# A change to a kernel

A Trainium2 kernel in raw Bass. Each change is traced through the code before it is run; then its result is given, and at the end why.

## The inputs

From the reference program:

~~~python
kernel_name = 'mk_flamingo_gated_d1_seqx_r4_268c7f'
~~~

The reference program's inputs, by name, type and shape:

~~~text
x: float32 [32, 128, 512]
ctx_2048: float32 [32, 128, 512]
g_xattn: float32 [1]
g_ffn: float32 [1]
L0_xattn_q_w: float32 [512, 512]
L0_xattn_q_b: float32 [512]
L0_xattn_k_w: float32 [512, 512]
L0_xattn_k_b: float32 [512]
L0_xattn_v_w: float32 [512, 512]
L0_xattn_v_b: float32 [512]
L0_xattn_k_img_w: float32 [512, 512]
L0_xattn_k_img_b: float32 [512]
L0_xattn_v_img_w: float32 [512, 512]
L0_xattn_v_img_b: float32 [512]
L0_xattn_o_w: float32 [512, 512]
L0_xattn_o_b: float32 [512]
L0_xattn_norm_q_w: float32 [512]
L0_xattn_norm_k_w: float32 [512]
L0_xattn_norm_k_img_w: float32 [512]
L0_ffn_gate_w: float32 [512, 8]
L0_ffn_up_w: float32 [512, 2048]
L0_ffn_down_w: float32 [2048, 512]
L0_ffn_expert_weight: float32 [512, 512]
L0_ffn_ln_gamma: float32 [512]
L0_ffn_ln_beta: float32 [512]
~~~

## The kernel

This version passes the check below. Parts that the changes do not touch are left out, as marked.

~~~python
from contextlib import ExitStack
from types import SimpleNamespace
import concourse.bass as bass
from concourse import mybir
F32 = mybir.dt.float32
F32R = mybir.dt.float32r
ALU = mybir.AluOpType
ACT = mybir.ActivationFunctionType
AX = mybir.AxisListType
P = 128
D = 512
KT = D // P
NH = 16
HD = D // NH
HG = P // HD
NG = NH // HG
EPS_LN = 1e-5
EPS_RMS = 1e-6
DMA = 16
def flamingo_layer(nc, t, out):
    NB = t["x"].shape[0]
    INTER = t["down"].shape[1] // D * P
    NI = INTER // P
    NE = t["gate"].shape[1] // KT
    GB = D // P
    NGRP = NB // GB
    x2_dram = nc.dram_tensor("x2_scratch", [NB, P, D], F32, kind="Internal").ap()
    def at_least(eng, sem, value, apart=False):
        if isinstance(value, int) and value <= 0:
            return
        eng.wait_ge(sem, value)
        if apart and not isinstance(value, int):
            eng.sem_inc(passed[eng], 1)
    with ExitStack() as whole:
        def sem(name):
            return whole.enter_context(nc.semaphore(name))
        def sb(ctx, name, shape, dt=F32):
            return ctx.enter_context(nc.sbuf_tensor(name, shape, dt))
        wide = whole.enter_context(nc.psum_tensor("wide", [P, NG, D], F32))
        bank = [wide[:, n, :] for n in range(NG)]
        bank += [whole.enter_context(nc.psum_tensor(f"bank{n}", [P, D], F32))[:, :] for n in range(NG, 8)]
        ident = sb(whole, "ident", [P, P])
# ... lines 43 to 62 stand in the diff
        dv_x2, pe_V = sem("dv_x2"), sem("pe_V")
        ff = feed_forward_start(nc, whole, t, x2_dram, bank, ident, tanh_g, powers, W, fx, fy, pe_V, at_least, mm3)
        block = whole.enter_context(nc.Block())
        with ExitStack() as ctx:
            bk = sb(ctx, "bk", [P, D])
            bq = sb(ctx, "bq", [P, D])
            bv = sb(ctx, "bv", [P, D])
            tgbo = sb(ctx, "tgbo", [P, D])
            nqk = sb(ctx, "nqk", [P, D])
            xin = [sb(ctx, f"xin{n}", [P, D]) for n in range(2)]
            cin = [sb(ctx, f"cin{n}", [P, D]) for n in range(2)]
# ... lines 74 to 80 left out
            junk_k, junk_q = sb(ctx, "junk_k", [P, D]), sb(ctx, "junk_q", [P, D])
# ... lines 82 to 84 left out
            kd = sb(ctx, "kd", [P, 2, NG, HG, P], F32R)
            prob = sb(ctx, "prob", [P, NG, HG * P])
            pT_hi, pT_lo = sb(ctx, "pT_hi", [P, NG, HG * P], F32R), sb(ctx, "pT_lo", [P, NG, HG * P], F32R)
            aT = sb(ctx, "aT", [P, NG, P])
            aT_hi, aT_lo = sb(ctx, "aT_hi", [P, NG, P], F32R), sb(ctx, "aT_lo", [P, NG, P], F32R)
            st6, mv = sb(ctx, "st6", [P, 6]), sb(ctx, "mv", [P, 2])
            var, rstd = sb(ctx, "var", [P, 1]), sb(ctx, "rstd", [P, 1])
            ssk, ssq = sb(ctx, "ssk", [P, 1]), sb(ctx, "ssq", [P, 1])
            mk, mq = sb(ctx, "mk", [P, 1]), sb(ctx, "mq", [P, 1])
            rk, rq = sb(ctx, "rk", [P, 1]), sb(ctx, "rq", [P, 1])
# ... lines 95 to 102 stand in the diff
                sem("pe_" + n) for n in ("K", "Q", "Tx", "TP", "PV", "Tk", "Tq", "S", "O"))
            dv_kb, dv_qb, dv_kf, dv_qf, dv_xT, dv_pT, dv_ah, dv_aT, dv_vb, dv_kT, dv_qT, dv_mx, dv_rr, dv_bs, dv_st, dv_xn = (
                sem("dv_" + n) for n in ("kb", "qb", "kf", "qf", "xT", "pT", "ah", "aT", "vb", "kT", "qT", "mx", "rr", "bs", "st", "xn"))
            ac_sk, ac_sq, ac_xT, ac_pT, ac_aT, ac_v, ac_kT, ac_qT, ac_c, ac_e = (
                sem("ac_" + n) for n in ("sk", "sq", "xT", "pT", "aT", "v", "kT", "qT", "c", "e"))
            po_mk, po_rk, po_mq, po_rq, po_v, po_c, po_r, po_var, po_rs, po_p = (
                sem("po_" + n) for n in ("mk", "rk", "mq", "rq", "v", "c", "r", "var", "rs", "p"))
            BK, BQ, BTK, BTX, BTQ, BV, BO = (bank[n] for n in (4, 7, 6, 7, 4, 5, 6))
            BTP = [bank[n] for n in (5, 6, 4, 5)]
            def has(b):
                return not isinstance(b, int) or 0 <= b < NB
# ... lines 114 to 117 left out
            def first(b):
                return isinstance(b, int) and b == 0
            def run(eng, slot, before=None):
# ... lines 121 to 124 left out
                with eng.Fori(0, (NB - 6) // 2) as i:
# ... lines 126 to 128 left out
                    slot(b, b % 2)
            def parity_count(b, par):
                return (b - par) // 2 * DMA + DMA if isinstance(b, int) else (b - par) * (DMA // 2) + DMA
            def cols(a, k):
                return a[:, k * P:(k + 1) * P]
            def strip(h):
# ... lines 135 to 157 stand in the diff
                    if has(b) and has(b + 3):
                        at_least(sp, dv_xn, b + 2, apart=True)
                        load(b + 3, 1 - par, t["x"], xin, ld_x)
                    if has(b) and has(b + 2):
                        at_least(sp, ac_c, b + 1, apart=True)
                        at_least(sp, po_c, b + 1, apart=True)
                        load(b + 2, par, t["ctxT"], cin, ld_c)
                    if has(b):
# ... lines 166 to 172 stand in the diff
                            sp.dma_start(kd[strip(h), :, :, h, :].bitcast(F32), kT[strip(h), :, :, :].bitcast(F32)).then_inc(kd_in, DMA)
                    if has(b - 1):
                        at_least(sp, dv_x2, b, apart=True)
                        sp.dma_start(x2_dram[b - 1], x2[1 - par][:, :]).then_inc(st_x2[1 - par], DMA)
                    if is_slot(b, NB - 3):
                        for n in range(2):
                            sp.wait_ge(st_x2[n], GB // 2 * DMA)
                        ff.load_first(sp)
# ... lines 181 to 189 stand in the diff
                    mm.then_inc(s, 1)
                def turn_x(b):
                    if has(b - 1):
                        at_least(pe, dv_qb, b)
                    at_least(pe, dv_xn, b + 1)
                    turn(xn, BTX, pe_Tx)
                def turn_probs(a, b, g):
# ... lines 197 to 205 left out
                    for h in range(HG):
                        mm = pe.transpose(cols(BTP[g], h), prob[:, g, h * P:(h + 1) * P], ident[:, :])
                    mm.then_inc(pe_TP, 1)
                def values(a, g):
# ... lines 210 to 213 left out
                    mm = mm3(pe, bank[g], [(cols(v_hi, g), cols(v_lo, g))], [(pT_hi[:, g, :], pT_lo[:, g, :])])
                    if g == NG - 1:
                        mm.then_inc(pe_PV, 1)
                def scores(b):
                    at_least(pe, dv_qT, b + 1)
                    at_least(pe, kd_in, (b + 1) * (HG * DMA))
                    for g in range(NG):
# ... lines 221 to 237 stand in the diff
                        turn_probs(a, b, 0)
                        turn_probs(a, b, 1)
# ... lines 240 to 249 stand in the diff
                        at_least(pe, dv_kf, b + 1)
                        turn(kf, BTK, pe_Tk)
                    if has(a):
                        values(a, 0)
                        turn_probs(a, b, 3)
                        if b_last:
                            ff.turn(pe, 0, 2)
                        values(a, 1)
# ... lines 258 to 264 stand in the diff
                    if b_last:
                        pe.wait_ge(dv_pT, a * NG + 3)
                        ff.upward(pe, 0, 0)
# ... lines 268 to 283 stand in the diff
                run(pe, slot, before)
            @block.vector
            def _(dve):
                def sub(dst, a, hi):
                    return dve.tensor_tensor(dst, a, hi.bitcast(F32), ALU.subtract)
                def stats(b, par):
                    at_least(dve, ld_x[par], parity_count(b, par))
                    at_least(dve, po_rs, b)
                    dve.bn_stats(st6[:, :], xin[par][:, :]).then_inc(dv_bs, 1)
                    at_least(dve, dv_xn, b)
                    at_least(dve, dv_bs, b + 1, apart=True)
                    dve.bn_aggr(mv[:, :], st6[:, :]).then_inc(dv_st, 1)
                def normalise(b, par):
                    at_least(dve, po_rs, b + 1)
                    at_least(dve, pe_Tx, b)
                    dve.tensor_scalar(xn[:, :], xin[par][:, :], mv[:, 0:1], rstd[:, 0:1], ALU.subtract, ALU.mult).then_inc(dv_xn, 1)
                def lo_xT(b):
                    at_least(dve, ac_xT, b + 1)
                    sub(xnT_lo[:, :], BTX, xnT_hi[:, :]).then_inc(dv_xT, 1)
                def lo_probs(a, g):
                    at_least(dve, ac_pT, a * NG + (g + 1))
                    sub(pT_lo[:, g, :], BTP[g], pT_hi[:, g, :]).then_inc(dv_pT, 1)
                def maxima(b, g):
                    at_least(dve, pe_S, b * NG + (g + 1))
                    at_least(dve, ac_e, b * NG + (g + 1) - NG)
                    dve.tensor_reduce(nmx[:, g * HG:(g + 1) * HG], bank[g].rearrange("p (h k) -> p h k", h=HG),
                                      AX.X, ALU.max, negate=True).then_inc(dv_mx, 1)
                def inverse(b, g):
                    at_least(dve, ac_e, b * NG + (g + 1))
# ... lines 313 to 351 stand in the diff
                        if ff_pair(b - 1) is not None:
                            ff.normalise(dve, 0, ff_pair(b - 1) + 1)
# ... lines 354 to 359 stand in the diff
                    if has(b):
                        at_least(dve, ac_kT, b + 1)
# ... lines 362 to 378 stand in the diff
                        dve.tensor_scalar(aT_hi[:, :, :], aT[:, :, :], 0.0, None, ALU.add).then_inc(dv_ah, 1)
                        at_least(dve, dv_ah, a + 1)
                        sub(aT_lo[:, :, :], aT[:, :, :], aT_hi[:, :, :]).then_inc(dv_aT, 1)
# ... lines 382 to 393 stand in the diff
                            ff.stats(dve, 0, ff_pair(b))
                        inverse(b, 1)
                    if has(a):
                        at_least(dve, po_r, a + 1)
                        if has(a - 2):
                            at_least(dve, st_x2[1 - par], parity_count(a - 2, 1 - par))
                        at_least(dve, pe_O, a + 1)
                        dve.scalar_tensor_tensor(out=x2[1 - par][:, :], in0=BO, scalar=tanh_g[:, 0:1],
                                                 in1=xres[1 - par][:, :], op0=ALU.mult, op1=ALU.add).then_inc(dv_x2, 1)
                    if has(b):
                        inverse(b, 2)
                        if has(b + 2):
                            normalise(b + 2, par)
                        if ff_pair(b) is not None:
                            ff.normalise(dve, 0, ff_pair(b))
                            ff.stats(dve, 0, ff_pair(b) + 1)
                run(dve, slot, before)
            @block.scalar
            def _(act):
                def copy(dst, src):
                    return act.activation(dst, src, ACT.Copy)
                def hi_xT(b):
                    at_least(act, pe_Tx, b + 1)
                    copy(xnT_hi[:, :], BTX).then_inc(ac_xT, 1)
                def hi_ctx(b, par):
                    at_least(act, ld_c[par], parity_count(b, par))
                    at_least(act, pe_V, b)
                    copy(cT_hi[:, :], cin[par][:, :]).then_inc(ac_c, 1)
                def hi_probs(a, g):
                    at_least(act, pe_TP, a * NG + (g + 1))
                    copy(pT_hi[:, g, :], BTP[g]).then_inc(ac_pT, 1)
                def exps(b, g):
                    at_least(act, dv_mx, b * NG + (g + 1))
                    at_least(act, dv_rr, b * NG + (g + 1) - NG)
                    for h in range(HG):
                        n = g * HG + h
# ... lines 430 to 446 stand in the diff
                    if b_last:
                        ff.hi_T(act, 0, 0)
                    if has(a):
                        hi_probs(a, 0)
                    if has(b):
                        at_least(act, dv_kb, b + 1)
                        at_least(act, po_mk, b)
                        act.activation(junk_k[:, :], kb[:, :], ACT.Square, accum_out=ssk[:, :]).then_inc(ac_sk, 1)
# ... lines 455 to 458 left out
                        hi_probs(a, 2)
                    if b_last:
                        act.wait_ge(pe_V, NB)
                        ff.piece_hi(act, 0)
                    if has(b):
# ... lines 464 to 478 stand in the diff
                        at_least(act, dv_aT, a)
                    for h in range(HG):
                        if h == 2 and has(b):
                            at_least(act, pe_Tq, b + 1)
                            copy(qT_hi[:, :], BTQ).then_inc(ac_qT, 1)
                        if has(a):
                            i = copy(aT[strip(h), :, :], wide[strip(h), :, h * P:(h + 1) * P])
                    if has(a):
# ... lines 487 to 498 stand in the diff
                def power(r, m, got, count, s):
                    at_least(pool, got, count)
                    pool.tensor_tensor(r[:, :], m[:, :], powers[:, 0:1], ALU.pow).then_inc(s, 1)
                def inv_rms(b, ss, m, r, got, s_m, s_r, scale):
                    at_least(pool, got, b + 1, apart=True)
                    pool.tensor_scalar(m[:, :], ss[:, :], scale / D, scale * EPS_RMS, ALU.mult, ALU.add).then_inc(s_m, 1)
                    power(r, m, s_m, b + 1, s_r)
                def lo_ctx(b, par):
                    at_least(pool, ac_c, b + 1)
                    pool.tensor_tensor(cT_lo[:, :], cin[par][:, :], cT_hi[:, :].bitcast(F32), ALU.subtract).then_inc(po_c, 1)
                def inv_std(b):
                    at_least(pool, dv_xn, b)
                    at_least(pool, dv_st, b + 1, apart=True)
                    pool.tensor_scalar(var[:, :], mv[:, 1:2], EPS_LN, None, ALU.add).then_inc(po_var, 1)
                    power(rstd, var, po_var, b + 1, po_rs)
                def divide(b, g):
                    at_least(pool, dv_rr, b * NG + (g + 1))
                    p = prob[:, g, :].rearrange("p (h k) -> p h k", h=HG)
                    r = rr[:, g * HG:(g + 1) * HG].unsqueeze(2).broadcast_to([P, HG, P])
# ... lines 518 to 527 stand in the diff
                        inv_rms(b, ssk, mk, rk, ac_sk, po_mk, po_rk, 1.0)
                    if has(a):
                        divide(a, 3)
# ... lines 531 to 540 stand in the diff
                        divide(b, 0)
                        if has(b + 2):
                            inv_std(b + 2)
                        if ff_pair(b) is not None:
                            ff.inv_std(pool, 0, ff_pair(b))
                        divide(b, 1)
                        divide(b, 2)
                        if ff_pair(b) is not None:
                            ff.inv_std(pool, 0, ff_pair(b) + 1)
                run(pool, slot, before)
        with ExitStack() as ctx:
            feed_forward(nc, ctx, block, ff, t, out, x2_dram, bank, ident, tanh_g, powers, dv_x2, st_x2, at_least, mm3)
def feed_forward_start(nc, whole, t, x2_dram, bank, ident, tanh_g, powers, W, fx, fy, pe_V, at_least, mm3):
    NB = t["x"].shape[0]
    NI = t["down"].shape[1] // D
    NE = t["gate"].shape[1] // KT
    GB = D // P
    def sb(name, shape, dt=F32):
        return whole.enter_context(nc.sbuf_tensor(name, shape, dt))
    def sem(name):
        return whole.enter_context(nc.semaphore(name))
    gamma, beta = sb("gamma", [P, D]), sb("beta", [P, D])
    ga_hi, ga_lo = sb("ga_hi", [P, KT * NE], F32R), sb("ga_lo", [P, KT * NE], F32R)
    ga_raw = sb("ga_raw", [P, KT * NE])
# ... lines 565 to 568 left out
    xT_hi, xT_lo = W["wk"]
    ex_hi, ex_lo = W["wo"]
    up = [(W["wq"][0][:, n, :], W["wq"][1][:, n, :]) for n in range(KT)]
    down = [(W["wv"][0][:, n, :], W["wv"][1][:, n, :]) for n in range(KT)]
    xn = [fx[:, n, :] for n in range(GB)]
    y = [fy[:, n, :] for n in range(GB)]
# ... lines 575 to 578 left out
    ld_s = [sem(f"ld_s{n}") for n in range(nstage)]
    fh, fl, fcst, ld_g, ga_split = (sem("f_" + n) for n in ("hi", "lo", "consts", "ld_g", "ga_split"))
    ld_x = [sem(f"fld_x{n}") for n in range(GB)]
    ld_r, st_o = ([sem(f"f{s}{n}") for n in range(GB)] for s in ("ld_r", "st_o"))
    pe_T, pe_G, pe_TG, pe_U, pe_D, pe_E = (sem("fpe_" + n) for n in ("T", "G", "TG", "U", "D", "E"))
    ac_T, ac_G, ac_r, ac_h, ac_m = (sem("fac_" + n) for n in ("T", "G", "r", "h", "m"))
    dv_T, dv_bs, dv_st, dv_xn, dv_top, dv_s, dv_h, dv_l, dv_y, dv_yb, dv_ys, dv_a, dv_o = (
        sem("fdv_" + n) for n in ("T", "bs", "st", "xn", "top", "s", "h", "l", "y", "yb", "ys", "a", "o"))
    po_var, po_rs, po_r, po_yv, po_ys = (sem("fpo_" + n) for n in ("var", "rs", "r", "yv", "ys"))
    pieces = []
    place = {}
    def piece(kind, n):
        place[kind, n] = len(pieces)
        tiles = KT if kind == "ex" else NI
        pieces.append((t[kind].rearrange("p (i n) -> p i n", i=tiles)[:, n, :], kind, n))
    for i in range(NI):
        piece("up", i)
        piece("down", i)
        if NI - KT - 2 <= i < NI - 2:
            piece("ex", i - (NI - KT - 2))
# ... lines 599 to 603 left out
    def load_x(sp, g, j):
        sp.dma_start(xn[j], x2_dram[g * GB + j]).then_inc(ld_x[j], DMA)
    def load_piece(sp, n):
        if n >= nstage:
            sp.wait_ge(fl, n - nstage + 1)
        sp.dma_start(stage[n % nstage], pieces[n][0]).then_inc(ld_s[n % nstage], DMA)
    def load_first(sp):
# ... lines 611 to 614 left out
        sp.dma_start(ga_raw[:, :], t["gate"]).then_inc(ld_g, DMA)
        for src, dst in (("gamma", gamma), ("beta", beta)):
            sp.dma_start(dst[:, :], t[src].broadcast_to([P, D])).then_inc(ld_g, DMA)
    def turn(pe, g, j):
        at_least(pe, dv_xn, g * GB + (j + 1))
        if isinstance(g, int) and g == 0:
            dst = bank[7]
            at_least(pe, dv_T, j)
        else:
            dst = bank[7 - j % 2 * 2]
# ... lines 625 to 628 left out
        for k in range(KT):
            mm = pe.transpose(dst[:, k * P:(k + 1) * P], xn[j][:, k * P:(k + 1) * P], ident[:, :])
        mm.then_inc(pe_T, 1)
    def turned(g, j):
        b = bank[7] if isinstance(g, int) and g == 0 else bank[7 - j % 2 * 2]
        return b.rearrange("p (k n) -> p k n", k=KT)
    def upward(pe, g, i):
# ... lines 636 to 643 left out
        mm3(pe, bank[4 + i % 2], [tuple(w[:, k * P:(k + 1) * P] for w in up[i]) for k in range(KT)],
            [(xT_hi[:, k, :], xT_lo[:, k, :]) for k in range(KT)]).then_inc(pe_U, 1)
# ... lines 646 to 648 left out
    def piece_hi(act, n):
        act.wait_ge(ld_s[n % nstage], (n // nstage + 1) * DMA)
        act.activation(parts(n)[0], stage[n % nstage], ACT.Copy).then_inc(fh, 1)
    def stats(dve, g, j):
        at_least(dve, ld_x[j], g * DMA + DMA)
        dve.bn_stats(st6[:, :], xn[j]).then_inc(dv_bs, 1)
        at_least(dve, po_rs, g * GB + j)
        at_least(dve, dv_xn, g * GB + j)
        at_least(dve, dv_bs, g * GB + (j + 1), apart=True)
        dve.bn_aggr(mv[:, :], st6[:, :]).then_inc(dv_st, 1)
    def normalise(dve, g, j):
        at_least(dve, po_rs, g * GB + (j + 1))
        dve.tensor_scalar(xn[j], xn[j], mv[:, 0:1], rstd[:, 0:1], ALU.subtract, ALU.mult).then_inc(dv_xn, 1)
# ... lines 662 to 665 left out
    def piece_lo(dve, n):
        hi, lo = parts(n)
        dve.wait_ge(fh, n + 1)
        dve.tensor_tensor(lo, stage[n % nstage], hi.bitcast(F32), ALU.subtract).then_inc(fl, 1)
    def prepare(dve):
        dve.wait_ge(ld_g, 3 * DMA)
        dve.tensor_scalar(gamma[:, :], gamma[:, :], tanh_g[:, 1:2], None, ALU.mult).then_inc(fcst, 1)
        dve.tensor_scalar(beta[:, :], beta[:, :], tanh_g[:, 1:2], None, ALU.mult).then_inc(fcst, 1)
# ... lines 674 to 678 left out
    def inv_std(pool, g, j):
        at_least(pool, dv_xn, g * GB + j)
        at_least(pool, dv_st, g * GB + (j + 1), apart=True)
        pool.tensor_scalar(var[:, :], mv[:, 1:2], EPS_LN, None, ALU.add).then_inc(po_var, 1)
        at_least(pool, po_var, g * GB + (j + 1))
        pool.tensor_tensor(rstd[:, :], var[:, :], powers[:, 0:1], ALU.pow).then_inc(po_rs, 1)
    return SimpleNamespace(**{n: v for n, v in locals().items() if n not in ("nc", "whole", "piece", "sb", "sem")})
def feed_forward(nc, ctx, block, ff, t, out, x2_dram, bank, ident, tanh_g, powers, dv_x2, st_x2, at_least, mm3):
    NB, NI, NE, GB = ff.NB, ff.NI, ff.NE, ff.GB
    NGRP = NB // GB
    def sb(name, shape, dt=F32):
        return ctx.enter_context(nc.sbuf_tensor(name, shape, dt))
    for name, w in (("up", ff.up), ("down", ff.down)):
        hi, lo = (sb(f"{name}_{part}", [P, NI - KT, D], F32R) for part in ("hi", "lo"))
        w += [(hi[:, n, :], lo[:, n, :]) for n in range(NI - KT)]
# ... lines 694 to 697 left out
    def run(eng, group, before=None, after=None):
# ... lines 699 to 701 left out
        with eng.Fori(1, NGRP - 1) as i:
# ... lines 703 to 711 left out
    first_new = ff.place["up", KT]
    def freed(eng):
        eng.wait_ge(dv_x2, NB)
        for n in range(2):
            eng.wait_ge(st_x2[n], NB // 2 * DMA)
    @block.sync
    def _(sp):
        def before():
            freed(sp)
            for n in range(GB):
                sp.sem_inc(ff.st_o[n], DMA)
# ... lines 723 to 729 left out
        def group(g):
            first, last = (static(g) and g == n for n in (0, NGRP - 1))
            for j in range(GB):
                if not first and not last:
# ... lines 734 to 736 left out
        def finish(g):
            for j in range(GB):
                at_least(sp, ff.st_o[j], g * DMA + DMA, apart=True)
                sp.dma_start(res[j][:, :], x2_dram[g * GB + j]).then_inc(ff.ld_r[j], DMA)
            for j in range(GB):
                at_least(sp, ff.dv_o, g * GB + (j + 1), apart=True)
                sp.dma_start(out[g * GB + j], res[j][:, :]).then_inc(ff.st_o[j], DMA)
        def after():
            finish(NGRP - 1)
            for j in range(GB):
                sp.wait_ge(ff.st_o[j], (NGRP + 1) * DMA)
        run(sp, group, before, after)
    @block.tensor
    def _(pe):
        def gate(g):
            at_least(pe, ff.ac_m, g * GB - 1)
            mm3(pe, ff.BG[0:NE, :], [(ff.ga_hi[:, k * NE:(k + 1) * NE], ff.ga_lo[:, k * NE:(k + 1) * NE]) for k in range(KT)],
                [(ff.xT_hi[:, k, :], ff.xT_lo[:, k, :]) for k in range(KT)]).then_inc(ff.pe_G, 1)
        def downward(g, i):
# ... lines 756 to 758 left out
            for j in range(GB):
# ... lines 760 to 762 left out
                mm = mm3(pe, bank[j], [(ff.hT_hi[i % 2][:, c], ff.hT_lo[i % 2][:, c])],
                         [ff.down[i]], first=i == 0, last=i == NI - 1)
            mm.then_inc(ff.pe_D, 1)
        def expert(g, j):
            if static(g) and g == 0 and j == 0:
                pe.wait_ge(ff.fl, ff.have("ex", KT - 1))
# ... lines 769 to 775 left out
            mm3(pe, ff.BE[j], [(ff.xT_hi[:, k, c], ff.xT_lo[:, k, c]) for k in range(KT)],
                [(ff.ex_hi[:, k, :], ff.ex_lo[:, k, :]) for k in range(KT)]).then_inc(ff.pe_E, 1)
        def group(g):
            last = static(g) and g == NGRP - 1
            first = static(g) and g == 0
            if not first:
                ff.upward(pe, g, 0)
                gate(g)
            for i in range(1, NI):
                ff.upward(pe, g, i)
                if i == 1:
                    if first:
# ... lines 788 to 791 left out
                    for j in range(GB):
                        mm = pe.transpose(ff.BTG[:, j * NE:(j + 1) * NE], ff.lg[0:NE, j * P:(j + 1) * P], ident[0:NE, 0:NE])
                    mm.then_inc(ff.pe_TG, 1)
                downward(g, i - 1)
            for j in range(GB):
                expert(g, j)
                if not last:
# ... lines 799 to 801 left out
            if not last:
# ... lines 803 to 805 left out
    def _(act):
        def copy(dst, src):
            return act.activation(dst, src, ACT.Copy)
        def before():
            act.wait_ge(ff.ld_g, 3 * DMA)
            copy(ff.ga_hi[:, :], ff.ga_raw[:, :]).then_inc(ff.ga_split, 1)
            for n in range(1, ff.nstage):
                ff.piece_hi(act, n)
        def tile_hi(g, i):
# ... lines 815 to 819 left out
            copy(ff.hT_hi[i % 2][:, :], ff.hid[:, :]).then_inc(ff.ac_h, 1)
# ... lines 821 to 827 left out
        def group(g):
            last = static(g) and g == NGRP - 1
            for i in range(NI):
                tile_hi(g, i)
                if i == 0:
                    at_least(act, ff.pe_G, g + 1)
                    copy(ff.lg[:, :], ff.BG[0:NE, :]).then_inc(ff.ac_G, 1)
# ... lines 835 to 838 left out
            for j in range(GB):
                weigh(g, j)
                if not last:
# ... lines 842 to 844 left out
    def _(dve):
        def hidden(g, i):
# ... lines 847 to 849 left out
            dve.tensor_tensor(ff.hid[:, :], ff.relu[:, :], ff.relu[:, :], ALU.mult).then_inc(ff.dv_h, 1)
# ... lines 851 to 869 left out
        def result(g, j):
            at_least(dve, ff.dv_ys, g * GB + (j + 1))
            dve.scalar_tensor_tensor(out=ff.y[j][:, :], in0=ff.y[j][:, :], scalar=ymv[:, j, 0:1], in1=ff.gamma[:, :],
                                     op0=ALU.subtract, op1=ALU.mult).then_inc(ff.dv_a, 1)
# ... lines 874 to 876 left out
            dve.scalar_tensor_tensor(out=res[j][:, :], in0=ff.y[j][:, :], scalar=yrstd[:, j:j + 1], in1=res[j][:, :],
                                     op0=ALU.mult, op1=ALU.add).then_inc(ff.dv_o, 1)
        def group(g):
            last = static(g) and g == NGRP - 1
            for i in range(NI):
# ... lines 882 to 893 left out
                if not last and i >= NI - 2 * GB:
                    (ff.normalise if i % 2 else ff.stats)(dve, g + 1, (i - (NI - 2 * GB)) // 2)
            if not last:
                for j in range(GB):
                    ff.lo_T(dve, g + 1, j)
            for j in range(GB):
                add(g, j)
                if last:
# ... lines 902 to 905 left out
    def _(pool):
# ... lines 907 to 911 left out
        def residual(g, j):
            at_least(pool, ff.ld_r[j], g * DMA + DMA)
# ... lines 914 to 917 left out
        def group(g):
            last = static(g) and g == NGRP - 1
            if not (static(g) and g == 0):
                finish(g - 1)
            if not last:
                for j in range(GB):
                    ff.inv_std(pool, g + 1, j)
# ... lines 925 to 931 left out
def kernel(**inputs):
# ... lines 933 to 942 left out
    arrays = {
        "x": f("x"),
        "ctxT": ctxt.transpose(0, 2, 1).reshape(nb, KT, P, P).transpose(0, 2, 1, 3).reshape(nb, P, KT * P),
        "ident": np.eye(P, dtype=np.float32),
        "g_xattn": f("g_xattn").reshape(1, 1),
        "g_ffn": f("g_ffn").reshape(1, 1),
        "wq": rows_on_partitions(f("L0_xattn_q_w").T),
        "wk": rows_on_partitions(f("L0_xattn_k_img_w").T),
        "wv": rows_on_partitions(f("L0_xattn_v_img_w").T),
        "wo": rows_on_partitions(f("L0_xattn_o_w").T),
        "bq": f("L0_xattn_q_b").reshape(1, D),
        "bk": f("L0_xattn_k_img_b").reshape(1, D),
        "bv": f("L0_xattn_v_img_b").reshape(1, D),
        "bo": f("L0_xattn_o_b").reshape(1, D),
        "nq": f("L0_xattn_norm_q_w").reshape(1, D),
        "nk": f("L0_xattn_norm_k_img_w").reshape(1, D),
        "gate": rows_on_partitions(f("L0_ffn_gate_w")),
        "up": up.reshape(KT, P, -1, P).transpose(1, 2, 0, 3).reshape(P, -1),
# ... lines 961 to 972 left out
~~~

## The check

Each version is built for the chip and then run in the instruction-level simulator with its race detector on. The run must end, and the outputs must be finite and agree with the reference within bounds. A version can fail by a data race, a semaphore race, a deadlock, NaN or inf, wrong values, a read of memory that it has not written, or a refusal by the build. The simulator fills memory that was never written with NaN and refuses most reads of bytes that still belong to an earlier tile.

## Change 1, to the kernel above

~~~diff
--- before.py
+++ after.py
@@ -43,20 +43,21 @@
         gains = sb(whole, "gains", [P, 2])
         tanh_g = sb(whole, "tanh_g", [P, 2])
         powers = sb(whole, "powers", [P, 1])
-        s_const = sem("constants_loaded")
-        n_const = DMA * 3
+        s_ident, s_gains = sem("ident_loaded"), sem("gains_loaded")
         passed = {e: sem(f"passed_{n}") for n, e in enumerate((nc.sync, nc.tensor, nc.vector, nc.gpsimd))}
         s_tanh = sem("tanh_done")
         s_pow = sem("powers_set")
-        def mm3(eng, dst, stat, mov, first=True, last=True):
+        def mm3(eng, dst, stat, mov, first=True, last=True, ready=None):
             n = len(stat)
             for k, ((ah, al), (bh, bl)) in enumerate(zip(stat, mov)):
+                if ready:
+                    ready(k)
                 eng.matmul(dst, ah, bh, start=first and k == 0, stop=False)
                 eng.matmul(dst, ah, bl, start=False, stop=False)
                 mm = eng.matmul(dst, al, bh, start=False, stop=last and k == n - 1)
             return mm
-        W = {n: (sb(whole, n + "_hi", [P, KT, D], F32R), sb(whole, n + "_lo", [P, KT, D], F32R))
-             for n in ("wk", "wq", "wv", "wo")}
+        WN = ("wk", "wq", "wv", "wo")
+        W = {n: (sb(whole, n + "_hi", [P, KT, D], F32R), sb(whole, n + "_lo", [P, KT, D], F32R)) for n in WN}
         fx = sb(whole, "fx", [P, GB, D])
         fy = sb(whole, "fy", [P, GB, D])
         st_x2 = [sem(f"st_x2_{n}") for n in range(2)]
@@ -95,8 +96,9 @@
             nmx = sb(ctx, "nmx", [P, NH])
             rs = sb(ctx, "rs", [P, NH])
             rr = sb(ctx, "rr", [P, NH])
-            w_stage = [prob[:, :, :], fx[:, :, :]]
-            ld_w, ld_b = [sem(f"ld_w{n}") for n in range(4)], sem("ld_b")
+            w_stage = [prob, fx, fy, fx]
+            ld_w = [[sem(f"ld_w{n}{k}") for k in range(KT)] for n in range(4)]
+            ld_bk, ld_bq, ld_bv, ld_bo, ld_n = (sem("ld_" + n) for n in ("bk", "bq", "bv", "bo", "norms"))
             ld_x, ld_c, ld_r = ([sem(f"{s}{n}") for n in range(2)] for s in ("ld_x", "ld_c", "ld_r"))
             wh, wl, cst, kdz, kd_in = sem("weights_hi"), sem("weights_lo"), sem("row_consts"), sem("kd_zero"), sem("kd_in")
             pe_K, pe_Q, pe_Tx, pe_TP, pe_PV, pe_Tk, pe_Tq, pe_S, pe_O = (
@@ -135,23 +137,33 @@
                 return slice(h * HD, (h + 1) * HD)
             @block.sync
             def _(sp):
+                def weight(n):
+                    w = t[WN[n]].rearrange("p (k n) -> p k n", k=KT)
+                    for k in range(KT):
+                        sp.dma_start(w_stage[n][:, k, :], w[:, k, :]).then_inc(ld_w[n][k], DMA)
+                def row(dst, src, s):
+                    sp.dma_start(dst[:, :], t[src].broadcast_to([P, D])).then_inc(s, DMA)
                 def load(b, par, src, dst, s):
                     sp.dma_start(dst[par][:, :], src[b]).then_inc(s[par], DMA)
                 def before():
-                    sp.dma_start(ident[:, :], t["ident"]).then_inc(s_const, DMA)
+                    load(0, 0, t["x"], xin, ld_x)
+                    sp.dma_start(ident[:, :], t["ident"]).then_inc(s_ident, DMA)
+                    load(0, 0, t["ctxT"], cin, ld_c)
+                    weight(0)
+                    row(bk, "bk", ld_bk)
+                    weight(1)
+                    row(nqk, "nq", ld_n)
+                    row(junk_q, "nk", ld_n)
+                    row(bq, "bq", ld_bq)
+                    load(1, 1, t["x"], xin, ld_x)
+                    weight(2)
+                    row(bv, "bv", ld_bv)
+                    load(1, 1, t["ctxT"], cin, ld_c)
                     for n in range(2):
-                        sp.dma_start(gains[:, n:n + 1], t[("g_xattn", "g_ffn")[n]].broadcast_to([P, 1])).then_inc(s_const, DMA)
-                    load(0, 0, t["x"], xin, ld_x)
-                    load(0, 0, t["ctxT"], cin, ld_c)
-                    for n, name in enumerate(("wk", "wq", "wv", "wo")):
-                        if n >= 2:
-                            sp.wait_ge(wl, n - 1)
-                        sp.dma_start(w_stage[n % 2], t[name].rearrange("p (k n) -> p k n", k=KT)).then_inc(ld_w[n], DMA)
-                        if n == 1:
-                            for dst, src in ((bk, "bk"), (bq, "bq"), (bv, "bv"), (tgbo, "bo"), (nqk, "nq"), (junk_k, "nk")):
-                                sp.dma_start(dst[:, :], t[src].broadcast_to([P, D])).then_inc(ld_b, DMA)
-                            load(1, 1, t["x"], xin, ld_x)
-                            load(1, 1, t["ctxT"], cin, ld_c)
+                        sp.dma_start(gains[:, n:n + 1], t[("g_xattn", "g_ffn")[n]].broadcast_to([P, 1])).then_inc(s_gains, DMA)
+                    row(tgbo, "bo", ld_bo)
+                    sp.wait_ge(wl, 2 * KT)
+                    weight(3)
                     sp.wait_ge(dv_xn, 1)
                     load(2, 0, t["x"], xin, ld_x)
                 def slot(b, par):
@@ -166,7 +178,7 @@
                         at_least(sp, dv_x2, b - 1, apart=True)
                         load(b, par, t["x"], xres, ld_r)
                         if first(b):
-                            sp.wait_ge(kdz, 1)
+                            sp.wait_ge(kdz, 2)
                         at_least(sp, ac_kT, b + 1, apart=True)
                         at_least(sp, dv_kT, b + 1, apart=True)
                         for h in range(HG):
@@ -181,9 +193,11 @@
                 run(sp, slot, before)
             @block.tensor
             def _(pe):
-                wk, wq, wv, wo = ([(h[:, k, :], l[:, k, :]) for k in range(KT)] for h, l in (W[n] for n in ("wk", "wq", "wv", "wo")))
+                wk, wq, wv, wo = ([(h[:, k, :], l[:, k, :]) for k in range(KT)] for h, l in (W[n] for n in WN))
                 cT = [(cols(cT_hi, k), cols(cT_lo, k)) for k in range(KT)]
                 xT = [(cols(xnT_hi, k), cols(xnT_lo, k)) for k in range(KT)]
+                def split_weight(b, n):
+                    return (lambda k: pe.wait_ge(wl, n * KT + k + 1)) if first(b) else None
                 def turn(src, dst, s):
                     for k in range(KT):
                         mm = pe.transpose(cols(dst, k), cols(src, k), ident[:, :])
@@ -221,17 +235,15 @@
                         mm3(pe, bank[g], [(cols(qT_hi, g), cols(qT_lo, g))],
                             [tuple(kd[:, n, g, :, :].rearrange("p h k -> p (h k)") for n in range(2))]).then_inc(pe_S, 1)
                 def before():
-                    pe.wait_ge(s_const, n_const)
+                    pe.wait_ge(s_ident, DMA)
                     turn_x(0)
                 def slot(b, par):
                     a = b - 1
                     b_last = is_slot(b, NB)
                     if has(b):
-                        if first(b):
-                            pe.wait_ge(wl, 1)
                         at_least(pe, po_c, b + 1)
                         at_least(pe, dv_qT, b)
-                        mm3(pe, BK, cT, wk).then_inc(pe_K, 1)
+                        mm3(pe, BK, cT, wk, ready=split_weight(b, 0)).then_inc(pe_K, 1)
                     if b_last:
                         ff.turn(pe, 0, 0)
                     if has(a):
@@ -240,10 +252,8 @@
                     if b_last:
                         ff.turn(pe, 0, 1)
                     if has(b):
-                        if first(b):
-                            pe.wait_ge(wl, 2)
                         at_least(pe, dv_xT, b + 1)
-                        mm3(pe, BQ, xT, wq).then_inc(pe_Q, 1)
+                        mm3(pe, BQ, xT, wq, ready=split_weight(b, 1)).then_inc(pe_Q, 1)
                     if has(a):
                         turn_probs(a, b, 2)
                     if has(b):
@@ -258,7 +268,7 @@
                         values(a, 2)
                         if b_last:
                             ff.turn(pe, 0, 3)
-                    if has(b + 1):
+                    if has(b + 1) and not first(b):
                         turn_x(b + 1)
                     if has(a):
                         values(a, 3)
@@ -268,16 +278,16 @@
                     if has(b):
                         at_least(pe, dv_qf, b + 1)
                         turn(qf, BTQ, pe_Tq)
-                        if first(b):
-                            pe.wait_ge(wl, 3)
-                        mm3(pe, BV, cT, wv).then_inc(pe_V, 1)
+                        mm3(pe, BV, cT, wv, ready=split_weight(b, 2)).then_inc(pe_V, 1)
                     if has(a):
                         at_least(pe, ac_aT, a + 1)
                     if has(b):
                         scores(b)
+                    if first(b):
+                        turn_x(1)
                     if has(a):
                         if first(a):
-                            pe.wait_ge(wl, 4)
+                            pe.wait_ge(wl, 4 * KT)
                         at_least(pe, dv_aT, a + 1)
                         at_least(pe, dv_kT, b + 1 if has(b) else b)
                         mm3(pe, BO, [(aT_hi[:, g, :], aT_lo[:, g, :]) for g in range(NG)], wo).then_inc(pe_O, 1)
@@ -313,39 +323,47 @@
                     at_least(dve, po_p, b * NG + (g + 1) - NG)
                     hs = slice(g * HG, (g + 1) * HG)
                     dve.reciprocal(rr[:, hs], rs[:, hs]).then_inc(dv_rr, 1)
+                def weight_lo(n, k):
+                    hi, lo = W[WN[n]]
+                    dve.wait_ge(wh, n * KT + k + 1)
+                    sub(lo[:, k, :], w_stage[n][:, k, :], hi[:, k, :]).then_inc(wl, 1)
                 def before():
+                    dve.memset(kd[:, 0, :, :, :].bitcast(mybir.dt.uint32), 0).then_inc(kdz, 1)
                     stats(0, 0)
-                    dve.memset(kd[:, :, :, :, :].bitcast(mybir.dt.uint32), 0).then_inc(kdz, 1)
                     normalise(0, 0)
-                    for n, name in enumerate(("wk", "wq", "wv", "wo")):
-                        dve.wait_ge(wh, n + 1)
-                        sub(W[name][1][:, :, :], w_stage[n % 2], W[name][0][:, :, :]).then_inc(wl, 1)
-                        if n == 0:
-                            lo_xT(0)
-                        if n == 1:
-                            dve.wait_ge(ld_b, 6 * DMA)
-                            dve.tensor_tensor(nqk[:, :], nqk[:, :], junk_k[:, :], ALU.mult).then_inc(cst, 1)
-                            dve.wait_ge(s_tanh, 1)
-                            dve.tensor_scalar(tgbo[:, :], tgbo[:, :], tanh_g[:, 0:1], None, ALU.mult).then_inc(cst, 1)
-                            stats(1, 1)
-                            normalise(1, 1)
-                    dve.wait_ge(cst, 2)
+                    weight_lo(0, 0)
+                    lo_xT(0)
+                    for k in range(1, KT):
+                        weight_lo(0, k)
+                    for k in range(KT):
+                        weight_lo(1, k)
                 def slot(b, par):
                     a = b - 1
                     b_last = is_slot(b, NB)
                     if has(b):
+                        if first(b):
+                            dve.wait_ge(ld_bk, DMA)
                         at_least(dve, pe_K, b + 1)
                         dve.tensor_tensor(kb[:, :], BK, bk[:, :], ALU.add).then_inc(dv_kb, 1)
                     if has(a):
                         inverse(a, 3)
+                        if first(a):
+                            weight_lo(3, 0)
                         if b_last:
                             ff.lo_T(dve, 0, 0)
                         lo_probs(a, 0)
+                        if first(a):
+                            weight_lo(3, 1)
                         lo_probs(a, 1)
                     if b_last:
                         ff.normalise(dve, 0, 3)
                         ff.lo_T(dve, 0, 1)
                     if has(b):
+                        if first(b):
+                            dve.wait_ge(ld_n, 2 * DMA)
+                            dve.tensor_tensor(nqk[:, :], nqk[:, :], junk_q[:, :], ALU.mult).then_inc(cst, 1)
+                            dve.wait_ge(cst, 1)
+                            dve.wait_ge(ld_bq, DMA)
                         at_least(dve, po_rk, b + 1)
                         dve.scalar_tensor_tensor(out=kf[:, :], in0=kb[:, :], scalar=rk[:, 0:1], in1=nqk[:, :],
                                                  op0=ALU.mult, op1=ALU.mult).then_inc(dv_kf, 1)
@@ -354,6 +372,8 @@
                         at_least(dve, pe_Q, b + 1)
                         dve.tensor_tensor(qb[:, :], BQ, bq[:, :], ALU.add).then_inc(dv_qb, 1)
                     if has(a):
+                        if first(a):
+                            weight_lo(3, 2)
                         lo_probs(a, 2)
                     if b_last:
                         ff.piece_lo(dve, 0)
@@ -362,17 +382,24 @@
                         sub(kT[:, 1, :, :], BTK.rearrange("p (g k) -> p g k", g=NG), kT[:, 0, :, :]).then_inc(dv_kT, 1)
                     if has(a):
                         lo_probs(a, 3)
+                        if first(a):
+                            weight_lo(3, 3)
                     if b_last:
                         ff.lo_T(dve, 0, 2)
                         ff.lo_T(dve, 0, 3)
                     if has(b):
                         at_least(dve, po_rq, b + 1)
                         dve.tensor_scalar(qf[:, :], qb[:, :], rq[:, 0:1], None, ALU.mult).then_inc(dv_qf, 1)
-                    if has(b + 1):
+                    if first(b):
+                        for k in range(KT):
+                            weight_lo(2, k)
+                        stats(1, 1)
+                    if has(b + 1) and not first(b):
                         lo_xT(b + 1)
                     if has(b):
                         at_least(dve, ac_qT, b + 1)
                         sub(qT_lo[:, :], BTQ, qT_hi[:, :]).then_inc(dv_qT, 1)
+                        normalise(1, 1) if first(b) else None
                     if has(a):
                         at_least(dve, ac_aT, a + 1)
                         at_least(dve, pe_O, a)
@@ -382,12 +409,19 @@
                     if b_last:
                         ff.prepare(dve)
                     if has(b):
+                        if first(b):
+                            dve.wait_ge(ld_bv, DMA)
                         at_least(dve, pe_V, b + 1)
                         at_least(dve, po_v, b)
                         dve.tensor_tensor(vb[:, :], BV, bv[:, :], ALU.add).then_inc(dv_vb, 1)
+                        if first(b):
+                            dve.wait_ge(ld_bo, DMA)
+                            dve.wait_ge(s_tanh, 1)
+                            dve.tensor_scalar(tgbo[:, :], tgbo[:, :], tanh_g[:, 0:1], None, ALU.mult).then_inc(cst, 1)
                         for g in range(NG):
                             maxima(b, g)
                         inverse(b, 0)
+                        lo_xT(1) if first(b) else None
                         if has(b + 2):
                             stats(b + 2, par)
                         if ff_pair(b) is not None:
@@ -430,17 +464,17 @@
                         i = act.activation(prob[:, g, h * P:(h + 1) * P], cols(bank[g], h), ACT.Exp,
                                            bias=nmx[:, n:n + 1], scale=1.0, accum_out=rs[:, n:n + 1])
                     i.then_inc(ac_e, 1)
+                def weight_hi(n, k):
+                    act.wait_ge(ld_w[n][k], DMA)
+                    copy(W[WN[n]][0][:, k, :], w_stage[n][:, k, :]).then_inc(wh, 1)
                 def before():
-                    act.wait_ge(s_const, n_const)
-                    act.activation(tanh_g[:, :], gains[:, :], ACT.Tanh).then_inc(s_tanh, 1)
                     hi_ctx(0, 0)
-                    for n, name in enumerate(("wk", "wq", "wv", "wo")):
-                        act.wait_ge(ld_w[n], DMA)
-                        copy(W[name][0][:, :, :], w_stage[n % 2]).then_inc(wh, 1)
-                        if n == 0:
-                            hi_xT(0)
-                    act.wait_ge(wl, 4)
-                    act.wait_ge(cst, 2)
+                    weight_hi(0, 0)
+                    hi_xT(0)
+                    for k in range(1, KT):
+                        weight_hi(0, k)
+                    for k in range(KT):
+                        weight_hi(1, k)
                 def slot(b, par):
                     a = b - 1
                     b_last = is_slot(b, NB)
@@ -464,15 +498,20 @@
                         at_least(act, pe_Tk, b + 1)
                         at_least(act, kd_in, b * (HG * DMA))
                         copy(kT[:, 0, :, :], BTK.rearrange("p (g k) -> p g k", g=NG)).then_inc(ac_kT, 1)
+                        if first(b):
+                            act.wait_ge(cst, 1)
                         at_least(act, dv_qb, b + 1)
                         at_least(act, po_mq, b)
                         act.activation(junk_q[:, :], qb[:, :], ACT.Square, accum_out=ssq[:, :]).then_inc(ac_sq, 1)
+                    if first(b):
+                        for k in range(KT):
+                            weight_hi(2, k)
                     if has(a):
                         hi_probs(a, 3)
                     if b_last:
                         ff.hi_T(act, 0, 2)
                         ff.hi_T(act, 0, 3)
-                    if has(b + 1):
+                    if has(b + 1) and not first(b):
                         hi_xT(b + 1)
                     if has(a):
                         at_least(act, pe_PV, a + 1)
@@ -487,12 +526,20 @@
                         i.then_inc(ac_aT, 1)
                     if has(b + 1):
                         hi_ctx(b + 1, 1 - par)
+                    if first(b):
+                        act.wait_ge(s_gains, 2 * DMA)
+                        act.activation(tanh_g[:, :], gains[:, :], ACT.Tanh).then_inc(s_tanh, 1)
+                        act.wait_ge(wl, KT)
                     if has(b):
                         for g in range(NG):
                             exps(b, g)
                             if g == 0:
                                 at_least(act, dv_vb, b + 1)
                                 copy(v_hi[:, :], vb[:, :]).then_inc(ac_v, 1)
+                                hi_xT(1) if first(b) else None
+                    if first(b):
+                        for k in range(KT):
+                            weight_hi(3, k)
                 run(act, slot, before)
             @block.gpsimd
             def _(pool):
@@ -518,10 +565,10 @@
                     pool.tensor_tensor(p, p, r, ALU.mult).then_inc(po_p, 1)
                 def before():
                     pool.memset(powers[:, :], -0.5).then_inc(s_pow, 1)
+                    pool.memset(kd[:, 1, :, :, :].bitcast(mybir.dt.uint32), 0).then_inc(kdz, 1)
                     pool.wait_ge(s_pow, 1)
                     inv_std(0)
                     lo_ctx(0, 0)
-                    inv_std(1)
                 def slot(b, par):
                     a = b - 1
                     if has(b):
@@ -531,10 +578,12 @@
                     if has(b):
                         inv_rms(b, ssq, mq, rq, ac_sq, po_mq, po_rq, float(HD))
                         if first(b):
+                            inv_std(1)
+                            lo_ctx(1, 1)
                             pool.wait_ge(cst, 2)
                         at_least(pool, ld_r[par], parity_count(b, par))
                         pool.tensor_tensor(xres[par][:, :], xres[par][:, :], tgbo[:, :], ALU.add).then_inc(po_r, 1)
-                        if has(b + 1):
+                        if has(b + 1) and not first(b):
                             lo_ctx(b + 1, 1 - par)
                         at_least(pool, ac_v, b + 1)
                         pool.tensor_tensor(v_lo[:, :], vb[:, :], v_hi[:, :].bitcast(F32), ALU.subtract).then_inc(po_v, 1)
~~~

### Trace

1. Hunks in order.
 - Constants: `s_const` becomes `s_ident`, `s_gains`; `mm3` gains `ready`; `WN` names the weights.
 - Staging: `w_stage = [prob, fx, fy, fx]`, 4x4 `ld_w`, and five row semaphores for `ld_b`.
 - SP `before`: pieces of weights, rows split up, `nk` into `junk_q`, weight 3 after `wl` 8. SP slot: `kdz` 2.
 - PE: per-piece `wl` waits; `turn_x(1)` moves behind `scores(0)`; `wl` 16 before O.
 - DVE: half the `kd` memset, `weight_lo`, and `stats/normalise(1, 1)`, `nqk`, `tgbo` moved into slot 0; weight 3 goes into slot 1.
 - ACT: `weight_hi`, tanh late, `hi_xT(1)` late, weight 3 at the end of slot 0.
 - Pool: the other `kd` half; `inv_std(1)` and `lo_ctx(1,1)` in slot 0.

2. Shapes and names. `prob` is [P, NG, HG*P] = [128, 4, 512]; `fx` and `fy` are [128, 4, 512]. Thus `w_stage[n][:, k, :]` is [128, 512], equal to `w[:, k, :]` and to `W[..][0][:, k, :]`. `ready=split_weight(b, n)` gives a lambda only for `first(b)`, else None, which `if ready` skips. No SBUF tensor is added. Semaphores grow by 17 (+1, +12, +4); the printed ones come to about 135 plus `nstage`, under the 256 that the Trainium skill gives per NeuronCore.

3. Weight counts. ACT increments `wh` in order: weight 0 gives 1-4, weight 1 5-8, weight 2 9-12 (slot 0), weight 3 13-16 (end of slot 0). DVE waits `n * KT + k + 1` and increments `wl` in the same order: 1-8 in `before`, 9-12 in slot 0, 13-16 in slot 1. PE waits the same values, 16 for O. Each `wl` step comes after its `wh` wait, so PE sees both hi and lo. Each `ld_w[n][k]` has one DMA and a wait of 16, so no two transfers share a count. `ld_n` and `s_gains` have two each and wait for 32, the full sum.

4. Are staging buffers reused too soon? `fx`: weight 1, then weight 3 after `sp.wait_ge(wl, 2 * KT)`. Value 8 means that DVE's four reads are done, and ACT's reads precede them through `wh`. `prob`: `exps(0, 0)` writes it behind `act.wait_ge(wl, KT)`, so DVE's last read is over. `fy` holds weight 2 only. The feed-forward's use of `fx` starts at slot NB-3 behind `st_x2`, hence behind O(0), which waited `wl` 16. Lines 74-80 and 82-84 are left out; nothing printed shows `fy` used in the attention part.

5. Rows. `bk`, `bq` and `bv` each get a wait of 16 before their add. `junk_q` holds `nk`: DVE multiplies it into `nqk`, increments `cst` to 1 and waits for that before `kf`. ACT's Square overwrites `junk_q`, but only after `act.wait_ge(cst, 1)`. `junk_k` is no longer preloaded. `tgbo` is scaled after `ld_bo` and `s_tanh`, giving `cst` 2, which Pool awaits before `xres`. `cst` moves on DVE alone.

6. `kd` zeroing. DVE clears `kd[:, 0]`, Pool clears `kd[:, 1]`, each adding 1 to `kdz`. Could 2 be met without both? There are only two increments, so no. SP then sends the strips, and PE's `kd_in` wait carries the order on. A GpSimd memset in SBUF is legal.

7. Does slot 0 lock up? SP's first wait in slot 0 is `dv_xn` ≥ 2 for `load(3, 1, ...)`, ahead of the `kd` transfers that `scores(0)` needs, so `normalise(1, 1)` must not depend on scores. DVE reaches it after kb, `nqk`, kf, qb, kT lo, qf, `weight_lo(2, k)`, `stats(1, 1)` and `qT_lo`.
 - `weight_lo(2)` needs `wh` 9-12: ACT issues them after the two Squares, which need `dv_kb`, `pe_Tk`, `cst` 1 and `dv_qb`, all earlier on DVE or PE.
 - `qT_lo` needs `ac_qT` 1, from `pe_Tq` 1, from `dv_qf` 1: PE's turn of `qf` stands before V.
 - `normalise(1)` needs `po_rs` 2: Pool's `inv_std(1)` follows `inv_rms(ssq)` and needs `dv_xn` 1 and `dv_st` 2, from `stats(1, 1)` just before. It also needs `pe_Tx` 1, from `turn_x(0)`.
 So `dv_xn` reaches 2 with no score, and SP goes on; its other waits (`ac_c` 1, `po_c` 1, `kdz` 2, `ac_kT` 1, `dv_kT` 1) are already due.

8. Rest of slot 0. Pool stops in `lo_ctx(1, 1)` until `ac_c` 2; ACT's `hi_ctx(1, 1)` needs `pe_V` 1; V needs `wl` 12. Pool's earlier `po_rq` is already given, so there is no cycle there. Then ACT does tanh, DVE's `vb` has `pe_V` 1, `tgbo` has `s_tanh`, and Pool gets `cst` 2. `maxima` needs `pe_S`, which needs `dv_qT` 1 and `kd_in` 64. `exps(0, 0)` needs `dv_mx` 1; `copy(v_hi)` needs `dv_vb`; then `hi_xT(1)` needs `pe_Tx` 2, given by `turn_x(1)` behind `scores(0)`. That turn waits only for `dv_qb` 1 and `dv_xn` 2. DVE's `lo_xT(1)`, after `inverse(0, 0)`, waits `ac_xT` 2, which ACT gives before its next exps. All close.

9. Statistics for blocks 1 and 2. `bn_stats` for 1 waits `po_rs` 1; `mv` is overwritten after `dv_xn` 1. `rstd` is overwritten after Pool's `dv_xn` 1. Block 2: `stats(2, 0)` waits `ld_x[0]` 32 and `po_rs` 2; SP issued `load(2, 0)` after `wl` 8 and `dv_xn` 1. Pool's `inv_std(2)` follows `divide(0, 0)`; `normalise(2)` waits `po_rs` 3 and `pe_Tx` 2, so `xn` is not overwritten under `turn_x(1)`. Slot 1 skips nothing needed: `lo_xT(2)`, `hi_xT(2)` and `lo_ctx(2, 0)` return because `first(1)` is false.

10. PSUM banks. BTX and BQ are bank 7. `turn_x(1)` waits `dv_qb` 1, so DVE's read of BQ is over. ACT reads bank 7 after `pe_Tx` 2, DVE after `ac_xT` 2, and Q(1) writes there only after `dv_xT` 2. The collision rule in the Trainium skill (two engines on one bank and quadrant) is kept by these waits. `xnT_hi` is rewritten after `pe_Tx` 2; Q(0) was earlier on PE, and the skill says matmuls complete in program order. Pauses inside `mm3` leave banks 4, 7 and 5 half summed: is anyone reading them? Bank 7 was freed by `dv_xT` 1; bank 4's reader waits `pe_K`, bank 5's `pe_V`. The hidden waits of `turn_probs` (197-205) cannot be checked, but banks 4, 5 and 6 keep their order of use.

11. Weight 3 in slot 1. `weight_lo(3, 0)` follows `inverse(0, 3)` and needs `wh` 13, given at the end of ACT's slot 0 with no dependence on DVE's slot 1. The last piece follows `lo_probs(0, 3)`, whose turn stands on PE before O. Then `wl` is 16 and O runs. K(1) needs `po_c` 2, given by Pool in slot 0.

12. Late tanh. `tanh_g` is read by DVE alone in the printed lines (`tgbo`, x2, `prepare`), all behind `s_tanh` 1 in slot 0. `ident` is read by PE behind `s_ident` 16.

13. Weighing. No step left a fault open. The riskiest new access is `exps(0, 0)` into `prob`, the staging of weight 0; `act.wait_ge(wl, KT)` closes it. The riskiest wait is SP's `dv_xn` 2 before the `kd` transfers, closed by `normalise(1, 1)` standing before `maxima`. The remaining doubt is in the unprinted allocations. The forecast is that the version passes.

Verdict before the run: it passes the check (chance of passing: 88 in 100).

### Result

The version passed the check.

## Why change 1 passed

A near version failed with a semaphore race:

~~~text
SemaphoreRace: Activation (I-2064) waits for semaphore $162 ld_w0 >= 16, which can be met by SP (I-55) (incremented it to 16) and also by SP (I-58) (incremented it to 64): on hardware the wait may pass after either.
~~~

From that version to this one (the hunks that bear on the fault; 6 others are left out):

~~~diff
--- before.py
+++ after.py
@@ -98,5 +98,5 @@
             rr = sb(ctx, "rr", [P, NH])
             w_stage = [prob, fx, fy, fx]
-            ld_w = [sem(f"ld_w{n}") for n in range(4)]
+            ld_w = [[sem(f"ld_w{n}{k}") for k in range(KT)] for n in range(4)]
             ld_bk, ld_bq, ld_bv, ld_bo, ld_n = (sem("ld_" + n) for n in ("bk", "bq", "bv", "bo", "norms"))
             ld_x, ld_c, ld_r = ([sem(f"{s}{n}") for n in range(2)] for s in ("ld_x", "ld_c", "ld_r"))
@@ -141,5 +141,5 @@
                     w = t[WN[n]].rearrange("p (k n) -> p k n", k=KT)
                     for k in range(KT):
-                        sp.dma_start(w_stage[n][:, k, :], w[:, k, :]).then_inc(ld_w[n], DMA)
+                        sp.dma_start(w_stage[n][:, k, :], w[:, k, :]).then_inc(ld_w[n][k], DMA)
                 def row(dst, src, s):
                     sp.dma_start(dst[:, :], t[src].broadcast_to([P, D])).then_inc(s, DMA)
@@ -463,5 +466,5 @@
                     i.then_inc(ac_e, 1)
                 def weight_hi(n, k):
-                    act.wait_ge(ld_w[n], (k + 1) * DMA)
+                    act.wait_ge(ld_w[n][k], DMA)
                     copy(W[WN[n]][0][:, k, :], w_stage[n][:, k, :]).then_inc(wh, 1)
                 def before():
~~~

The place most easily broken is the per-piece wait on the weight loads. `weight(n)` issues four DMAs with no wait between them, and `weight_hi` must know that piece k itself has landed. Here each piece has its own semaphore: `then_inc(ld_w[n][k], DMA)` is met by `act.wait_ge(ld_w[n][k], DMA)`, so 16 can only come from that transfer.

The near version put all four pieces on `ld_w[n]` and waited for `(k + 1) * DMA`. Its message names the wait for `ld_w0 >= 16`, which could be met by I-55 (to 16) or I-58 (to 64), likely the first and last of the four pieces of weight 0. The Trainium skill's DMA page gives the rule: up to 16 engines finish independently, so early increments of later DMAs can fill the count before the first has landed; it asks for one semaphore per in-flight slot. Page and message agree.

`ld_n` and `s_gains` still take two DMAs each, but their waits ask for 32, the full total. The old `ld_b` did the same with six, and old `ld_w[n]` had one DMA per semaphore. Six other hunks of the near diff are not printed, and no run without them is shown; the message itself names only `ld_w0`, which the printed hunks change.

On a chip. No chip run of this version is shown, and a pass in the simulator leaves that open.

The trace in hindsight. The forecast was right. Step 3 decided it: each `ld_w[n][k]` has one DMA and a wait of 16, while `ld_n` and `s_gains` wait for 32. That is the line the near version lacked, although step 13 ranked `exps(0, 0)` into `prob` as the riskiest access. Recounted: semaphores 135 plus `nstage`, growth 17, `kd_in` 64, `ld_x[0]` 32. Step 4 rested on left-out lines for other uses of `fy` and for the body of `load_first`, step 10 on those inside `turn_probs`; the pass settles these for the simulator only.

To carry over. When one load is cut into several DMAs that are in flight together and the consumer waits piece by piece, check that each piece has its own semaphore; a shared one is sound only where each increment that a wait does not count is ordered after that wait or after the increments it counts, or where the wait is on the full total.
